# A change to a kernel

A Trainium2 kernel in raw Bass. Each change is traced through the code before it is run; then its result is given, and at the end why.

## The inputs

From the reference program:

~~~python
kernel_name = 'mk_sandwich_d1_jaxref_r4_8b3aa0'
~~~

The reference program's inputs, by name, type and shape:

~~~text
L0_attn_x: float32 [4, 1024, 256]
L0_attn_Wq: float32 [256, 256]
L0_attn_bq: float32 [256]
L0_attn_Wk: float32 [256, 256]
L0_attn_bk: float32 [256]
L0_attn_Wv: float32 [256, 256]
L0_attn_bv: float32 [256]
L0_attn_Wp: float32 [256, 256]
L0_attn_bp: float32 [256]
L0_ffn_w1_w: float32 [1024, 256]
L0_ffn_w1_s: float32 [1024]
L0_ffn_w2_w: float32 [1024, 256]
L0_ffn_w2_s: float32 [1024]
L0_ffn_h1_w: float32 [1024, 1024]
L0_ffn_h1_s: float32 [1024]
L0_ffn_h2_w: float32 [1024, 1024]
L0_ffn_h2_s: float32 [1024]
L0_ffn_w3_w: float32 [256, 1024]
L0_ffn_w3_s: float32 [256]
~~~

## The kernel

This version passes the check below. Parts that the changes do not touch are left out, as marked.

~~~python
from contextlib import ExitStack
from dataclasses import dataclass
import concourse.bass as bass
from concourse import mybir
F32 = mybir.dt.float32
F32R = mybir.dt.float32r
BF16 = mybir.dt.bfloat16
I32 = mybir.dt.int32
ACT = mybir.ActivationFunctionType
ALU = mybir.AluOpType
AX = mybir.AxisListType
P = 128
BATCH, SEQ, DIM = 4, 1024, 256
HEADS, HEAD_DIM = 16, 16
HIDDEN = 1024
TOKENS = BATCH * SEQ
BLK = 512
BLOCKS = TOKENS // BLK
TILES = BLK // P
CT = DIM // P
QK = 2 * CT
HT = HIDDEN // P
QUAD = 4
# ... lines 24 to 39 stand in the diff
W3_AT = H2_AT + HT * HIDDEN
W_ALL = W3_AT + HT * DIM
W_CHUNK = W_ALL // QUADS
# ... lines 43 to 80 left out
def load_tail_y(sp, y_scr, tail_in, b, u):
    y_blk = y_scr.rearrange("(b c a d) t -> b c a d t", b=BATCH, c=CT, d=2 * HEAD_DIM)
    tokens = slice(u * BLK, (u + 1) * BLK)
    for c in range(CT):
        sp.dma_start(tail_in.y[:, c, :], y_blk[b, c, :, 0:HEAD_DIM, tokens]).then_inc(tail_in.y_loaded, 16)
        sp.dma_start(tail_in.sums[:, c, :], y_blk[b, c, :, HEAD_DIM:HEAD_DIM + 1, tokens]
                     .to_broadcast([P // HEAD_DIM, HEAD_DIM, BLK])).then_inc(tail_in.y_loaded, 16)
TAIL_LOADS = 2 * CT
INVERT_PARTS = 4
def invert_sums(dve, tail_in, t, part):
    if part == 0:
        dve.wait_ge(tail_in.y_loaded, 16 * TAIL_LOADS * (t + 1))
    n = CT * BLK // INVERT_PARTS
    sums = tail_in.sums[:, :, :].rearrange("p c t -> p (c t)")[:, part * n:(part + 1) * n]
    dve.reciprocal(sums, sums).then_inc(tail_in.inverted, 1)
def divide_y(dve, tail_in, t):
# ... lines 97 to 124 stand in the diff
        def right(name, shape, dt):
            return until_ffn.enter_context(nc.sbuf_tensor(name, shape, dt, side="right"))
        def sb(name, shape, dt):
            return keep.enter_context(nc.sbuf_tensor(name, shape, dt))
        c = Constants(
            signs=sb("signs", [P, 4, CT, DIM], F32R),
            alpha=sb("alpha", [P, QK], F32),
            bias=sb("bias", [P, QK], F32),
            alpha_row=sb("alpha_row", [P, 2, DIM], F32),
            bias_row=sb("bias_row", [P, 2, DIM], F32),
            out_row=sb("out_row", [P, DIM], F32),
            scales=sb("scales", [P, S_ALL], F32),
            ident=sb("ident", [P, P], F32),
            gather=sb("gather", [P, 2 * CT, 2 * HEADS], BF16),
            eps=sb("eps", [P, 1], F32),
            top_norms=sb("top_norms", [2 * HEADS, BLOCKS], F32),
# ... lines 141 to 153 stand in the diff
        project(nc, x, attn_w, attn_wT, attn_b, attn_b_rows, ffn_s, ffn_s3, c, q_scr, k_scr, v_scr, m_scr, quads)
        W = sb("W", [P, W_ALL], F32R)
        w_bits = sb("w_bits", [P, QUADS], F32)
        tail_in = TailInput(
            y=sb("y", [P, CT, BLK], F32),
            sums=sb("sums", [P, CT, BLK], F32),
            x1=sb("x1_0", [P, TILES, DIM], F32),
            y_stored=[keep.enter_context(nc.semaphore(f"y_stored{u}")) for u in range(2)],
            y_loaded=keep.enter_context(nc.semaphore("y_loaded")),
            inverted=keep.enter_context(nc.semaphore("inverted")),
            y_done=keep.enter_context(nc.semaphore("y_done")),
            x_loaded=[keep.enter_context(nc.semaphore(f"xr_loaded{u}")) for u in range(2)],
        )
        attention(nc, c, q_scr, k_scr, v_scr, m_scr, y_scr, ffn_w, w_scr, W, w_bits, quads, x, tail_in)
        until_ffn.close()
        tail_ffn(nc, x, y_scr, c, W, w_bits, tail_in, out)
def project(nc, x, attn_w, attn_wT, attn_b, attn_b_rows, ffn_s, ffn_s3, const, q_scr, k_scr, v_scr, m_scr, quads):
    signs, alpha, bias, ident, eps, gather = (const.signs, const.alpha, const.bias, const.ident, const.eps,
                                              const.gather)
    ROWS = BATCH * HEADS
    x_blk = x.rearrange("b (h t p) c -> (b h) p t c", p=P, t=TILES)
    q_rows = q_scr.rearrange("s (b c p) t -> s b p c t", p=P, c=CT)
    k_rows = k_scr.rearrange("s (b c p) t -> s b p c t", p=P, c=CT)
    v_rows = v_scr.rearrange("(b q p) s n -> b q p s n", p=P, q=HEADS // QUAD)
    with ExitStack() as ctx:
        def sb(name, shape, dt):
# ... lines 180 to 193 stand in the diff
        product = sb("product", [1, 1], F32)
        warm = sb("warm", [P, 1], F32)
        bound = sb("bound", [1, 1], F32)
        ones = sb("ones", [1, ROWS], F32)
        zeros, shift, shift_stored = quads.zeros, quads.shift, quads.shift_stored
        w_nat = sb("w_nat", [P, QK, DIM], F32)
        w_tr = sb("w_tr", [P, 4, CT, DIM], F32)
        abs_sum = sb("abs_sum", [P, QK], F32)
        abs_tr = sb("abs_tr", [P, 2, CT, DIM], F32)
# ... lines 203 to 207 left out
        xT_ps = ctx.enter_context(nc.psum_tensor("xT_ps", [P, CT, BLK], F32))
        qk_ps = ctx.enter_context(nc.psum_tensor("qk_ps", [P, QK, BLK], F32))
        v_ps = ctx.enter_context(nc.psum_tensor("v_ps", [P, TILES, DIM], F32))
        norm_ps = xT_ps[0:2 * HEADS, 0, :]
        top_ps = xT_ps[0:1, 0, 0:2 * HEADS]
        bound_ps = xT_ps[0:ROWS, 1, 0:1]
# ... lines 214 to 228 left out
        aug_done = sem("aug_done")
        abs_done = sem("abs_done")
# ... lines 231 to 238 stand in the diff
        norms_done = sem("norms_done")
        norms_read = sem("norms_read")
# ... lines 241 to 251 left out
        bound_set = sem("bound_set")
# ... lines 253 to 258 left out
        stored = quads.stored
        block = ctx.enter_context(nc.Block())
        def steps(eng, first, body):
# ... lines 262 to 268 left out
            body(window(0, 0))
            body(window(0, 1))
            with eng.Fori(1, BATCH - 1) as b:
                body(window(b, 0))
                body(window(b, 1))
            for n in range(BLOCKS - 2, BLOCKS + 2):
                body(window(n // 2, n % 2))
        def v_shaped(row):
            return row[:, 0, :].rearrange("p (q j d) -> p q j d", j=QUAD, d=HEAD_DIM).unsqueeze(2)\
                .to_broadcast([P, HEADS // QUAD, TILES, QUAD, HEAD_DIM])
        def is_first(n):
            return isinstance(n, int) and n == 0
        @block.sync
        def _(sp):
            def load(n, u):
# ... lines 284 to 295 stand in the diff
                    if stack_groups:
                        if u == 0:
# ... lines 298 to 312 stand in the diff
                    sp.dma_start(v_rows[b, :, :, TILES * u:TILES * (u + 1), :].rearrange("q p s n -> p q (s n)"),
                                 v_aug[u][:, :, :, :, :].rearrange("p q t j n -> p q (t j n)"))\
                        .then_inc(stored[u], 16)
# ... lines 316 to 325 left out
            for u in range(2):
                sp.wait_ge(norm_done, TILES * (u + 1))
# ... lines 328 to 337 stand in the diff
                dve.wait_ge(x_loaded[u], 16 * (b + 1))
                for t in range(TILES):
                    dve.bn_stats(stats[:, t, :], x_in[u][:, t, :]).then_inc(stats_done, 1)
                dve.wait_ge(stats_done, TILES * (n + 1))
                dve.sem_inc(stats_seen, 1)
                for t in range(TILES):
                    dve.bn_aggr(mean_var[:, t, :], stats[:, t, :]).then_inc(var_done, 1)
            def normalise(b, u, n):
# ... lines 346 to 350 left out
                for t in range(TILES):
                    dve.tensor_scalar(x_norm[u][:, t, :], x_in[u][:, t, :], mean_var[:, t, 0:1],
                                      rstd[:, t:t + 1], ALU.subtract, ALU.mult).then_inc(norm_done, 1)
            def low_of_x(b, u, n):
# ... lines 355 to 366 stand in the diff
                dve.tensor_tensor(v_aug[u][:, :, :, :, 0:HEAD_DIM],
                                  v_ps[:, :, :].rearrange("p t (q j d) -> p q t j d", j=QUAD, d=HEAD_DIM),
                                  v_shaped(const.alpha_row), ALU.mult).then_inc(v_scaled, 1)
            def top_norm(b, u, n):
                dve.wait_ge(norms_done, n + 2)
                dve.tensor_reduce(const.top_norms[:, bass.ds(n, 1)], norm_ps, AX.X, ALU.max)\
                    .then_inc(norms_read, 1)
            def first(b, u, n):
# ... lines 375 to 379 left out
                dve.tensor_reduce(abs_sum[:, :], w_nat[:, :, :], AX.X, ALU.add,
                                  apply_absolute_value=True).then_inc(summed, 1)
                dve.wait_ge(summed, 1)
                dve.tensor_scalar(alpha[:, :], abs_sum[:, :], 1.0 / DIM, None, ALU.mult).then_inc(alpha_done, 1)
                low_of_x(b, u, n)
            def body(blocks):
                if blocks[1]:
                    normalise(*blocks[1])
# ... lines 388 to 394 stand in the diff
                if blocks[1]:
                    low_of_x(*blocks[1])
                if blocks[0] and is_first(blocks[0][2]):
                    dve.wait_ge(alpha_summed, 1)
                    dve.tensor_copy(const.alpha_row[:, :, :], alpha_ps).then_inc(alpha_row_done, 1)
                    dve.wait_ge(alpha_row_done, 1)
                    dve.wait_ge(aug_set, 4)
            steps(dve, first, body)
            dve.wait_ge(norms_read, BLOCKS + 1)
            dve.tensor_reduce(top[:, :], const.top_norms[:, :], AX.X, ALU.max).then_inc(top_done, 1)
            dve.wait_ge(top_turned, 1)
            dve.tensor_reduce(top_qk[:, :], top_ps.rearrange("a (s h) -> a s h", s=2), AX.X,
                              ALU.max).then_inc(top_done, 1)
            dve.wait_ge(top_done, 2)
            dve.tensor_scalar(product[:, :], top_qk[:, 0:1], top_qk[:, 1:2], NORMS_MARGIN, ALU.mult,
                              ALU.mult).then_inc(product_done, 1)
# ... lines 411 to 417 stand in the diff
            pool.memset(ident[:, :], 0.0).then_inc(filled, 1)
            pool.wait_ge(filled, 1)
            pool.affine_select(out=ident[:, :], in_=ident[:, :], compare_op=ALU.not_equal, fill=1.0,
                               base=0, pattern=[[-1, P]], channel_multiplier=1).then_inc(ident_set, 1)
            pool.memset(mean_w[:, :], 1.0 / DIM).then_inc(mean_w_set, 1)
            for u in range(2):
                pool.memset(v_aug[u][:, :, :, :, HEAD_DIM:HEAD_DIM + 1], 1.0).then_inc(aug_set, 1)
                pool.memset(v_aug[u][:, :, :, :, HEAD_DIM + 1:], 0.0).then_inc(aug_set, 1)
            pool.memset(gather[:, :, :], 1.0).then_inc(filled, 1)
            pool.wait_ge(filled, 2)
            pool.affine_select(out=gather[:, :, :], in_=gather[:, :, :], compare_op=ALU.is_ge, fill=0.0,
                               base=0, pattern=[[P, QK], [-HEAD_DIM, 2 * HEADS]],
                               channel_multiplier=1).then_inc(filled, 1)
            pool.wait_ge(filled, 3)
# ... lines 432 to 458 stand in the diff
        @block.scalar
        def _(act):
# ... lines 461 to 463 left out
            def high_of_x(b, u, n):
                act.wait_ge(xT_done, n + 1)
                if not isinstance(n, int) or n >= 2:
                    act.wait_ge(v_done, n - 1)
# ... lines 468 to 474 stand in the diff
                                   scale=alpha[:, m:m + 1]).then_inc(qk_copied, 1)
            def high_of_qk(b, u, n):
# ... lines 477 to 491 stand in the diff
                std_of(b, u, n)
                std_of(0, 1, 1)
# ... lines 494 to 501 left out
            def body(blocks):
                if blocks[0]:
                    copy_qk(*blocks[0], range(0, CT))
                if blocks[1]:
                    high_of_x(*blocks[1])
                if blocks[0]:
# ... lines 508 to 515 stand in the diff
            steps(act, first, body)
            act.wait_ge(product_done, 1)
            act.activation(bound[:, :], product[:, :], ACT.Sqrt).then_inc(root_done, 1)
            act.activation(warm[:, :], eps[:, :], ACT.Exp)
        @block.tensor
        def _(pe):
            def turn_x(b, u, n):
                pe.wait_ge(norm_done, TILES * (n + 1))
                if not is_first(n):
                    pe.wait_ge(lo_done, n)
                    if not isinstance(n, int) or n >= 2:
                        pe.wait_ge(norms_read, n - 1)
# ... lines 528 to 532 left out
            def project_qk(b, u, n, tiles):
# ... lines 534 to 536 left out
                for m in tiles:
                    if not is_first(n):
                        pe.wait_ge(qk_copied, QK * (n - 1) + m + 1)
# ... lines 540 to 564 left out
            def sum_squares(b, u, n):
                pe.wait_ge(square_done, n + 1)
                pe.wait_ge(norms_read, n + 1)
                for m in range(QK):
                    i = pe.matmul(norm_ps, gather[:, m, :], square[u][:, m, :], start=(m == 0), stop=(m == QK - 1))
                i.then_inc(norms_done, 1)
# ... lines 571 to 573 left out
            def body(blocks):
                if blocks[-2]:
                    if blocks[0]:
                        pe.wait_ge(lo_done, blocks[0][2] + 1)
                    sum_squares(*blocks[-2])
                if blocks[0]:
                    project_qk(*blocks[0], range(0, CT))
                if blocks[1]:
                    turn_x(*blocks[1])
                if blocks[0]:
                    project_qk(*blocks[0], range(CT, QK))
                    project_v(*blocks[0])
                    if is_first(blocks[0][2]):
                        pe.wait_ge(filled, 4)
            steps(pe, first, body)
            pe.wait_ge(top_done, 1)
            pe.transpose(top_ps, top[:, :], ident[0:2 * HEADS, 0:2 * HEADS]).then_inc(top_turned, 1)
            pe.wait_ge(root_done, 1)
            pe.wait_ge(bound_set, 2)
            pe.matmul(bound_ps, ones[:, :], bound[:, :], start=True, stop=True).then_inc(bound_spread, 1)
def attention(nc, const, q_scr, k_scr, v_scr, m_scr, y_scr, ffn_w, w_scr, W, w_bits, quads, x, tail_in):
    m_rows = m_scr.rearrange("s h (i p) -> (h i) s p", p=P)
    q_st, k_st, v_st, loaded, stored = quads.q, quads.k, quads.v, quads.loaded, quads.stored
    with ExitStack() as ctx:
        def sb(name, shape, dt):
            return ctx.enter_context(nc.sbuf_tensor(name, shape, dt))
# ... lines 600 to 612 stand in the diff
        mx_m_loaded = sem("mx_m_loaded")
        scored = sem("scored")
        probs_ready = sem("probs_ready")
        pv_done = sem("pv_done")
        y_copied = sem("y_copied")
        y_stored = tail_in.y_stored
# ... lines 619 to 626 left out
        mx_split = sem("mx_split")
        mx_stored = sem("mx_stored")
# ... lines 629 to 653 stand in the diff
            def body(h, last):
                for u in range(2):
                    g = 2 * h + u
                    sp.wait_ge(y_copied, 2 * (g + 1) + 1)
# ... lines 658 to 664 stand in the diff
                        sp.dma_start(W[:, bass.ds((g + 1) * W_CHUNK, W_CHUNK)].bitcast(F32),
                                     w_scr[:, bass.ds((g + 1) * W_CHUNK, W_CHUNK)]).then_inc(w_loaded, 16)
                        if not last:
                            to_scratch(g + 2)
            load_quad(sp, q_scr, k_scr, v_scr, quads, 1, 1)
# ... lines 670 to 676 stand in the diff
            with sp.Fori(0, QUADS // 2 - 1) as h:
                body(h, False)
            for u in range(2):
                sp.wait_ge(y_stored[u], 16 * (QUADS // 2))
            load_tail_y(sp, y_scr, tail_in, 0, 0)
            sp.dma_start(tail_in.x1[:, :, :], x_by_block(x)[0]).then_inc(tail_in.x_loaded[0], 16)
            body(QUADS // 2 - 1, True)
        @block.gpsimd
        def _(pool):
            pool.sem_inc(y_copied, 1)
            pool.sem_inc(low_bits_done, 1)
            for s in (mx_turned, mx_split, mx_reduced):
                pool.sem_inc(s, 1)
            pool.sem_inc(mx_stored, 16)
            for u in range(2):
                pool.sem_inc(y_stored[u], 16)
        @block.tensor
        def _(pe):
            wide = pe.value_load(const.wide_range[:, :], min_val=0, max_val=1)
            with pe.If(wide):
                with pe.Fori(0, QUADS) as g:
                    pe.wait_ge(mx_loaded, 16 * 12 * (g + 1))
                    for a in range(N):
# ... lines 700 to 762 stand in the diff
            wide = dve.value_load(const.wide_range[:, :], min_val=0, max_val=1)
            with dve.If(wide):
                with dve.Fori(0, QUADS) as g:
# ... lines 766 to 783 stand in the diff
                    dve.wait_ge(low_bits_done, 2 * g + 1)
                    dve.wait_ge(w_loaded, 16 * (g + 1))
                    dve.tensor_scalar(low_bits[:, :], W[:, bass.ds(g * W_CHUNK, W_CHUNK)].bitcast(I32), LOW_BITS,
                                      None, ALU.bitwise_and).then_inc(low_bits_done, 1)
                    dve.wait_ge(low_bits_done, 2 * g + 2)
                    dve.tensor_reduce(w_bits[:, bass.ds(g, 1)], low_bits[:, :], AX.X, ALU.max)\
# ... lines 790 to 796 stand in the diff
                pair(h)
            for part in range(INVERT_PARTS):
                invert_sums(dve, tail_in, 0, part)
            divide_y(dve, tail_in, 0)
            pair(QUADS // 2 - 1)
def tail_ffn(nc, x, y_scr, const, W, w_bits, tail_in, out):
    signs, scales, ident, eps = const.signs, const.scales, const.ident, const.eps
    y, x_loaded, y_done = tail_in.y, tail_in.x_loaded, tail_in.y_done
    x_blk = x_by_block(x)
    o_blk = x_by_block(out)
    with ExitStack() as ctx:
        def sb(name, shape, dt):
            return ctx.enter_context(nc.sbuf_tensor(name, shape, dt))
        def sem(name):
            return ctx.enter_context(nc.semaphore(name))
        x1 = [tail_in.x1, sb("x1_1", [P, TILES, DIM], F32)]
        zn = sb("zn", [P, TILES, DIM], F32)
# ... lines 814 to 827 left out
        bank = [ctx.enter_context(nc.psum_tensor(f"ffn_ps{a}", [P, BLK], F32)) for a in range(BANKS)]
        side = ctx.enter_context(nc.psum_tensor("side_ps", [P, CT, BLK], F32))
# ... lines 830 to 833 left out
        def is_first(n):
            return isinstance(n, int) and n == 0
# ... lines 836 to 898 left out
        def _(sp):
# ... lines 900 to 916 left out
            for u in range(2):
                sp.wait_ge(tail_in.y_stored[u], 16 * (QUADS // 2 + 1))
# ... lines 919 to 1001 left out
        def _(act):
# ... lines 1003 to 1005 left out
            def high_of_y(t):
                act.wait_ge(y_done, t + 1)
                act.wait_ge(proj_done, t)
                act.activation(y_hi[:, :, :], y[:, :, :], ACT.Copy).then_inc(y_hi_done, 1)
            def high_of_x1(t):
                act.wait_ge(x2T_done, t + 1)
                act.activation(x2_hi[:, :, :], side[:, :, :], ACT.Copy).then_inc(x2_hi_done, 1)
            def high_of_hidden(i, n):
                act.wait_ge(prod_done, HT * i + n + 1)
                act.activation(h_hi[0][:, n, :], hid[n % 3][:, :], ACT.Copy).then_inc(hi1_done, 1)
            def gelu(i, layer, n):
# ... lines 1017 to 1019 left out
                done = 3 * HT * i + HT * (layer + 1) + n
                act.wait_ge(h_lo_done, done - 2)
# ... lines 1022 to 1051 left out
            high_of_y(0)
            act.activation(warm_sqrt[:, :], eps[:, :], ACT.Sqrt)
            ln_std(ln_z(0))
            ln_std(ln_x1(0))
            high_of_x1(0)
            blocks(act, step, end)
        @block.vector
        def _(dve):
            def ln_stats(n, src):
                for a in range(TILES):
                    dve.bn_stats(stats[:, a, :], src[:, a, :]).then_inc(ln_stats_done, 1)
                dve.wait_ge(ln_stats_done, TILES * (n + 1))
                dve.sem_inc(ln_stats_seen, 1)
                for a in range(TILES):
                    dve.bn_aggr(mean_var[:, a, :], stats[:, a, :]).then_inc(ln_var_done, 1)
            def ln_norm(n, dst, src, done):
# ... lines 1068 to 1070 left out
                for a in range(TILES):
                    dve.tensor_scalar(dst[:, a, :], src[:, a, :], mean_var[:, a, 0:1], rstd[:, a:a + 1],
                                      ALU.subtract, ALU.mult).then_inc(done, 1)
            def low_of_y(t):
                dve.wait_ge(y_hi_done, t + 1)
                dve.tensor_tensor(y_lo[:, :, :], y[:, :, :], y_hi[:, :, :].bitcast(F32),
                                  ALU.subtract).then_inc(y_lo_done, 1)
            def residual(t, b, u):
# ... lines 1079 to 1082 left out
                dve.tensor_tensor(zn[:, :, :], side_t, row_by_tile(const.alpha_row[:, 1, :], TILES),
                                  ALU.mult).then_inc(z_scaled, 1)
# ... lines 1085 to 1096 left out
            def low_of_x1(t):
                dve.wait_ge(x2_hi_done, t + 1)
                dve.tensor_tensor(x2_lo[:, :, :], side[:, :, :], x2_hi[:, :, :].bitcast(F32),
                                  ALU.subtract).then_inc(x2_lo_done, 1)
# ... lines 1101 to 1117 left out
            def low_of_hidden(i, layer, n):
# ... lines 1119 to 1123 left out
                dve.tensor_tensor(h_lo[a][:, n, :], hid[n % 3][:, :], h_hi[a][:, n, :].bitcast(F32),
                                  ALU.subtract).then_inc(h_lo_done, 1)
# ... lines 1126 to 1129 left out
            def step(i, u, ahead, behind):
                t = i + 1
                for n in range(HT):
# ... lines 1133 to 1135 left out
                    dve.scalar_tensor_tensor(hid[n % 3][:, :], bank_of(2 * n + 1)[:, :],
                                             scales[:, S2_AT + n:S2_AT + n + 1], gate[n % 3][:, :],
                                             ALU.mult, ALU.mult).then_inc(prod_done, 1)
# ... lines 1139 to 1146 left out
                for layer in (1, 2):
                    for n in range(HT):
# ... lines 1149 to 1151 left out
                        if layer == 1 and ahead:
                            if n < INVERT_PARTS // 2:
                                invert_sums(dve, tail_in, t, INVERT_PARTS // 2 + n)
                            elif n == INVERT_PARTS // 2:
                                divide_y(dve, tail_in, t)
                            elif n == 5:
# ... lines 1158 to 1164 left out
            dve.tensor_reduce(top_row_bits[:, :], w_bits[:, :], AX.X, ALU.max).then_inc(bits_done, 1)
            low_of_y(0)
            dve.wait_ge(bits_turned, 1)
            dve.tensor_reduce(top_bits[:, :], bits_ps, AX.X, ALU.max).then_inc(bits_done, 1)
            dve.wait_ge(bits_done, 2)
            dve.tensor_scalar(any_low[:, :], top_bits[:, :], 0.0, None, ALU.is_gt).then_inc(bits_done, 1)
            residual(0, 0, 0)
            low_of_x1(0)
            blocks(dve, step, lambda: finish_out(BLOCKS - 1, (BLOCKS - 1) % 2))
def kernel(L0_attn_x, L0_attn_Wq, L0_attn_bq, L0_attn_Wk, L0_attn_bk, L0_attn_Wv, L0_attn_bv, L0_attn_Wp,
           L0_attn_bp, L0_ffn_w1_w, L0_ffn_w1_s, L0_ffn_w2_w, L0_ffn_w2_s, L0_ffn_h1_w, L0_ffn_h1_s,
           L0_ffn_h2_w, L0_ffn_h2_s, L0_ffn_w3_w, L0_ffn_w3_s):
    import numpy as np
    import concourse.bacc as bacc
    from concourse.bass_utils import run_bass_kernel_spmd
    def rows(a):
# ... lines 1181 to 1185 left out
    arrays = {
        "x": np.asarray(L0_attn_x),
        "attn_w": rows(np.concatenate(attn[:2])),
        "attn_wT": np.stack([rows(a.T) for a in attn], axis=1),
        "attn_b": np.concatenate(attn_b[:2]).reshape(-1, P).T,
        "attn_b_rows": np.stack(attn_b[2:]),
        "ffn_w": np.concatenate([rows(a.T).reshape(P, -1) for a in ffn], axis=1),
# ... lines 1193 to 1203 left out
~~~

## The check

Each version is built for the chip and then run in the instruction-level simulator with its race detector on. The run must end, and the outputs must be finite and agree with the reference within bounds. A version can fail by a data race, a semaphore race, a deadlock, NaN or inf, wrong values, a read of memory that it has not written, or a refusal by the build. The simulator fills memory that was never written with NaN and refuses most reads of bytes that still belong to an earlier tile.

## Change 1, to the kernel above

~~~diff
--- before.py
+++ after.py
@@ -24,16 +24,19 @@
 QUADS = BATCH * HEADS // QUAD
 ST = SEQ // P
 QROWS = QUAD * HEAD_DIM
-STACK = 6 * HEAD_DIM
-STACK_M = STACK + 3
+HALF = 64
+PAIRS = QUAD // 2
+STACK = 3 * HEAD_DIM
+STACK_M = STACK + 2
+ONES_FROM = 32
 EPS = 1e-5
 SCALE = HEAD_DIM ** -0.5
 HEADROOM, BOUND_LIMIT = 40, 60
 NORMS_LIMIT = (BOUND_LIMIT / SCALE) ** 2
 NORMS_MARGIN = 1.05
 LOW_BITS = 0xFFF
-Q_PART = [0, 0, 1, 1, 0, 2]
-K_PART = [0, 1, 0, 1, 2, 0]
+Q_PART = [0, 1, 0]
+K_PART = [0, 0, 1]
 W1_AT, W2_AT = 0, CT * HIDDEN
 H1_AT = 2 * CT * HIDDEN
 H2_AT = H1_AT + HT * HIDDEN
@@ -97,28 +100,30 @@
     dve.wait_ge(tail_in.inverted, INVERT_PARTS * (t + 1))
     dve.tensor_tensor(tail_in.y[:, :, :], tail_in.y[:, :, :], tail_in.sums[:, :, :], ALU.mult)\
         .then_inc(tail_in.y_done, 1)
-def load_stacks(sp, q_scr, k_scr, q, k, g, done, groups=range(6)):
+def load_stacks(sp, q_scr, k_scr, q, k, g, done, groups=range(3)):
     for i in groups:
-        at = slice(i * HEAD_DIM, (i + 1) * HEAD_DIM)
-        for st, scr, s in ((q, q_scr, Q_PART[i]), (k, k_scr, K_PART[i])):
-            sp.dma_start(st[at, :, :], scr[s, bass.ds(g * QROWS, QROWS), :]
-                         .rearrange("(j d) t -> d j t", d=HEAD_DIM)).then_inc(done, 16)
+        for hh in range(2):
+            at = slice(hh * HALF + i * HEAD_DIM, hh * HALF + (i + 1) * HEAD_DIM)
+            for st, scr, s in ((q, q_scr, Q_PART[i]), (k, k_scr, K_PART[i])):
+                sp.dma_start(st[at, :, :].bitcast(F32), scr[s, bass.ds(g * QROWS, QROWS), :]
+                             .rearrange("(j h d) t -> h d j t", h=2, d=HEAD_DIM)[hh]).then_inc(done, 16)
 def load_v(sp, v_scr, quads, g, u):
     sp.dma_start(quads.v[u][:, :, :], v_scr[bass.ds(g * P, P), :, :]).then_inc(quads.loaded[u], 16)
 def load_quad(sp, q_scr, k_scr, v_scr, quads, g, u):
     load_stacks(sp, q_scr, k_scr, quads.q[u], quads.k[u], g, quads.loaded[u])
     load_v(sp, v_scr, quads, g, u)
-QUAD_LOADS = 6 * 2 + 1
-STORES = 3 * 2 + 1
+BOUND_SETS = 2 + 2 * 2 * 2
+QUAD_LOADS = 3 * 2 * 2 + 1
+STORES = 2 * 2 + 1
 def layer(nc, x, attn_w, attn_wT, attn_b, attn_b_rows, ffn_w, ffn_s, ffn_s3, out):
     dram = {}
     def scratch(name, shape, dt):
         dram[name] = nc.dram_tensor(name, shape, dt, kind="Internal").ap()
         return dram[name]
-    q_scr = scratch("q_scr", (3, BATCH * DIM, SEQ), BF16)
-    k_scr = scratch("k_scr", (3, BATCH * DIM, SEQ), BF16)
+    q_scr = scratch("q_scr", (2, BATCH * DIM, SEQ), F32)
+    k_scr = scratch("k_scr", (2, BATCH * DIM, SEQ), F32)
     v_scr = scratch("v_scr", (QUADS * P, ST, P), F32)
-    m_scr = scratch("m_scr", (3, BATCH * HEADS, SEQ), BF16)
+    m_scr = scratch("m_scr", (2, BATCH * HEADS, SEQ), F32)
     y_scr = scratch("y_scr", (QUADS * P, SEQ), F32)
     w_scr = scratch("w_scr", (P, W_ALL), F32)
     with ExitStack() as keep, ExitStack() as until_ffn:
@@ -141,13 +146,13 @@
             wide_range=sb("wide_range", [1, 1], I32),
         )
         quads = Quads(
-            q=[right(f"q_st{u}", [STACK_M, QUAD, SEQ], BF16) for u in range(2)],
-            k=[right(f"k_st{u}", [STACK_M, QUAD, SEQ], BF16) for u in range(2)],
+            q=[right(f"q_st{u}", [P, PAIRS, SEQ], F32R) for u in range(2)],
+            k=[right(f"k_st{u}", [P, PAIRS, SEQ], F32R) for u in range(2)],
             v=[right(f"v_st{u}", [P, ST, P], F32) for u in range(2)],
             loaded=[keep.enter_context(nc.semaphore(f"quad_loaded{u}")) for u in range(2)],
             m_loaded=[keep.enter_context(nc.semaphore(f"m_loaded{u}")) for u in range(2)],
-            zeros=right("zeros", [BATCH * HEADS, SEQ], BF16),
-            shift=right("shift", [BATCH * HEADS, SEQ], BF16),
+            zeros=right("zeros", [BATCH * HEADS, SEQ], F32R),
+            shift=right("shift", [BATCH * HEADS, SEQ], F32R),
             shift_stored=keep.enter_context(nc.semaphore("shift_stored")),
             stored=[keep.enter_context(nc.semaphore(f"stored{u}")) for u in range(2)],
         )
@@ -180,14 +185,13 @@
             return ctx.enter_context(nc.sbuf_tensor(name, shape, dt))
         def sem(name):
             return ctx.enter_context(nc.semaphore(name))
-        part = [[sb(f"part{s}{u}", [P, QK, BLK], BF16) for u in range(2)] for s in range(3)]
+        part = [[sb(f"part{s}{u}", [P, QK, BLK], F32R) for u in range(2)] for s in range(2)]
         v_aug = [sb(f"v_aug{u}", [P, HEADS // QUAD, TILES, QUAD, 2 * HEAD_DIM], F32) for u in range(2)]
         x_in = [sb(f"x_in{u}", [P, TILES, DIM], F32) for u in range(2)]
         x_norm = [sb(f"x_norm{u}", [P, TILES, DIM], F32) for u in range(2)]
         x_hi = [sb(f"x_hi{u}", [P, CT, BLK], F32R) for u in range(2)]
         x_lo = [sb(f"x_lo{u}", [P, CT, BLK], F32R) for u in range(2)]
         qk = [sb(f"qk{u}", [P, QK, BLK], F32) for u in range(2)]
-        rest = [sb(f"rest{u}", [P, QK, BLK], F32) for u in range(2)]
         square = [sb(f"square{u}", [P, QK, BLK], BF16) for u in range(2)]
         top = sb("top_of_blocks", [2 * HEADS, 1], F32)
         top_qk = sb("top_qk", [1, 2], F32)
@@ -231,8 +235,6 @@
         alpha_summed = sem("alpha_summed")
         alpha_row_done = sem("alpha_row_done")
         high_done = sem("high_done")
-        rest_done = sem("rest_done")
-        mid_done = sem("mid_done")
         low_done = sem("low_done")
         aug_set = sem("aug_set")
         square_done = sem("square_done")
@@ -284,12 +286,14 @@
                 sp.dma_start(x_in[u][:, :, :], x_blk[n]).then_inc(x_loaded[u], 16)
             def store_shift():
                 sp.wait_ge(shift_done, 1)
-                sp.wait_ge(bound_set, 6)
+                sp.wait_ge(bound_set, BOUND_SETS)
                 for u in range(2):
-                    sp.dma_start(quads.q[u][STACK:STACK + 1, :, :],
-                                 shift[u * QUAD:(u + 1) * QUAD, :]).then_inc(quads.m_loaded[u], 16)
-                for s, src in enumerate((shift, zeros, zeros)):
-                    sp.dma_start(m_scr[s], src[:, :]).then_inc(shift_stored, 16)
+                    for hh in range(2):
+                        at = hh * HALF + STACK
+                        sp.dma_start(quads.q[u][at:at + 1, :, :].bitcast(F32),
+                                     shift[hh * PAIRS:(hh + 1) * PAIRS, :].bitcast(F32)).then_inc(quads.m_loaded[u], 16)
+                for s, src in enumerate((shift, zeros)):
+                    sp.dma_start(m_scr[s], src[:, :].bitcast(F32)).then_inc(shift_stored, 16)
             def body(b, loads, stack_groups=None):
                 for u in range(2):
                     n = 2 * b + u
@@ -298,15 +302,16 @@
                             for w in range(2):
                                 sp.wait_ge(stored[w], 16 * (STORES * b + 1))
                             load_v(sp, v_scr, quads, 0, 0)
+                            sp.wait_ge(bound_set, BOUND_SETS)
                         load_stacks(sp, q_scr, k_scr, quads.q[0], quads.k[0], 0, quads.loaded[0], stack_groups[u])
-                    for s, (done, credit) in enumerate(((high_done, 0), (mid_done, 0), (low_done, 1))):
+                    for s, (done, credit) in enumerate(((high_done, 0), (low_done, 1))):
                         if s == 1 and loads:
                             sp.wait_ge(norm_done, TILES * (n + 3))
                             load(n + 4, u)
                         sp.wait_ge(done, credit + n + 1)
                         for scr, m in ((q_rows, 0), (k_rows, CT)):
                             sp.dma_start(scr[s, b, :, :, u * BLK:(u + 1) * BLK],
-                                         part[s][u][:, m:m + CT, :]).then_inc(stored[u], 16)
+                                         part[s][u][:, m:m + CT, :].bitcast(F32)).then_inc(stored[u], 16)
                     if isinstance(n, int) and n == BLOCKS - 1:
                         store_shift()
                     sp.wait_ge(aug_done, n + 1)
@@ -328,10 +333,10 @@
                 load(2 + u, u)
             with sp.Fori(0, BATCH - 2) as b:
                 body(b, True)
-            body(BATCH - 2, False, (range(0, 3), range(3, 6)))
+            body(BATCH - 2, False, (range(0, 2), range(2, 3)))
             body(BATCH - 1, False)
             for u in range(2):
-                sp.wait_ge(quads.m_loaded[u], 16)
+                sp.wait_ge(quads.m_loaded[u], 16 * 2)
         @block.vector
         def _(dve):
             def statistics(b, u, n):
@@ -355,12 +360,11 @@
                 dve.wait_ge(hi_done, n + 1)
                 dve.tensor_tensor(x_lo[u][:, :, :], xT_ps[:, :, :], x_hi[u][:, :, :].bitcast(F32),
                                   ALU.subtract).then_inc(lo_done, 1)
-            def rest_of_qk(b, u, n):
+            def low_of_qk(b, u, n):
                 dve.wait_ge(high_done, n + 1)
-                if not is_first(n):
-                    dve.wait_ge(low_done, n)
-                dve.tensor_tensor(rest[u][:, :, :], qk[u][:, :, :], part[0][u][:, :, :],
-                                  ALU.subtract).then_inc(rest_done, 1)
+                dve.wait_ge(stored[u], 16 * (STORES * b + 1))
+                dve.tensor_tensor(part[1][u][:, :, :], qk[u][:, :, :], part[0][u][:, :, :].bitcast(F32),
+                                  ALU.subtract).then_inc(low_done, 1)
             def scale_v(b, u, n):
                 dve.wait_ge(v_done, n + 1)
                 dve.wait_ge(stored[u], 16 * (STORES * b + 1))
@@ -388,7 +392,7 @@
                 if blocks[-2]:
                     top_norm(*blocks[-2])
                 if blocks[-1]:
-                    rest_of_qk(*blocks[-1])
+                    low_of_qk(*blocks[-1])
                     scale_v(*blocks[-1])
                 if blocks[2]:
                     statistics(*blocks[2])
@@ -411,7 +415,7 @@
             dve.wait_ge(product_done, 1)
             dve.tensor_scalar(const.wide_range[:, :], product[:, :], NORMS_LIMIT, None, ALU.is_gt)
             dve.wait_ge(bound_spread, 1)
-            dve.tensor_scalar(shift[:, :], zeros[:, :], bound_ps, HEADROOM / SCALE, ALU.subtract,
+            dve.tensor_scalar(shift[:, :], zeros[:, :].bitcast(F32), bound_ps, HEADROOM / SCALE, ALU.subtract,
                               ALU.add).then_inc(shift_done, 1)
         @block.gpsimd
         def _(pool):
@@ -432,27 +436,25 @@
             pool.affine_select(out=gather[:, :, :], in_=gather[:, :, :], compare_op=ALU.is_ge, fill=0.0,
                                base=HEAD_DIM - 1, pattern=[[-P, QK], [HEAD_DIM, 2 * HEADS]],
                                channel_multiplier=-1).then_inc(filled, 1)
-            for s in (low_done, rest_done, norms_done, norms_read):
+            for s in (low_done, norms_done, norms_read):
                 pool.sem_inc(s, 1)
             for u in range(2):
                 pool.sem_inc(stored[u], 16)
             pool.memset(ones[:, :], 1.0).then_inc(bound_set, 1)
-            pool.memset(zeros[:, :], 0.0).then_inc(bound_set, 1)
+            pool.memset(zeros[:, :].bitcast(F32), 0.0).then_inc(bound_set, 1)
             pool.wait_ge(bound_set, 2)
             for u in range(2):
-                pool.memset(quads.k[u][STACK:STACK_M, :, :], 1.0).then_inc(bound_set, 1)
-                pool.wait_ge(bound_set, 3 + 2 * u)
-                pool.memset(quads.q[u][STACK:STACK_M, :, :], 0.0).then_inc(bound_set, 1)
-                pool.wait_ge(bound_set, 4 + 2 * u)
+                for hh in range(2):
+                    rows = slice(hh * HALF + ONES_FROM, hh * HALF + STACK_M)
+                    pool.memset(quads.k[u][rows, :, :].bitcast(F32), 1.0).then_inc(bound_set, 1)
+                    pool.wait_ge(bound_set, 3 + 4 * u + 2 * hh)
+                    pool.memset(quads.q[u][rows, :, :].bitcast(F32), 0.0).then_inc(bound_set, 1)
+                    pool.wait_ge(bound_set, 4 + 4 * u + 2 * hh)
             pool.wait_ge(small_loaded, 16 * 5)
             pool.wait_ge(aug_set, 4)
             with pool.Fori(0, BATCH) as b:
                 for u in range(2):
                     n = 2 * b + u
-                    pool.wait_ge(mid_done, n + 1)
-                    pool.wait_ge(stored[u], 16 * (STORES * b + 1))
-                    pool.tensor_tensor(part[2][u][:, :, :], rest[u][:, :, :], part[1][u][:, :, :],
-                                       ALU.subtract).then_inc(low_done, 1)
                     pool.wait_ge(v_scaled, n + 1)
                     pool.tensor_tensor(v_aug[u][:, :, :, :, 0:HEAD_DIM], v_aug[u][:, :, :, :, 0:HEAD_DIM],
                                        v_shaped(const.bias_row), ALU.add).then_inc(aug_done, 1)
@@ -468,7 +470,7 @@
                 act.activation(x_hi[u][:, :, :], xT_ps[:, :, :], ACT.Copy).then_inc(hi_done, 1)
             def copy_qk(b, u, n, tiles):
                 if not is_first(n):
-                    act.wait_ge(rest_done, n)
+                    act.wait_ge(low_done, n)
                 for m in tiles:
                     act.wait_ge(qk_done, QK * n + m + 1)
                     act.activation(qk[u][:, m, :], qk_ps[:, m, :], ACT.Identity, bias=bias[:, m:m + 1],
@@ -477,15 +479,10 @@
                 act.wait_ge(qk_copied, QK * (n + 1))
                 act.wait_ge(stored[u], 16 * (STORES * b + 1))
                 act.activation(part[0][u][:, :, :], qk[u][:, :, :], ACT.Copy).then_inc(high_done, 1)
-            def mid_of_qk(b, u, n):
-                act.wait_ge(rest_done, n + 2)
-                act.wait_ge(stored[u], 16 * (STORES * b + 1))
-                act.activation(part[1][u][:, :, :], rest[u][:, :, :], ACT.Copy).then_inc(mid_done, 1)
             def squares(b, u, n):
                 if not is_first(n):
                     act.wait_ge(norms_done, n)
-                act.wait_ge(high_done, n + 1)
-                act.activation(square[u][:, :, :], part[0][u][:, :, :], ACT.Square).then_inc(square_done, 1)
+                act.activation(square[u][:, :, :], qk[u][:, :, :], ACT.Square).then_inc(square_done, 1)
             def first(b, u, n):
                 act.wait_ge(eps_set, 1)
                 act.activation(warm[:, :], eps[:, :], ACT.Sqrt)
@@ -508,8 +505,6 @@
                     copy_qk(*blocks[0], range(CT, QK))
                 if blocks[2]:
                     std_of(*blocks[2])
-                if blocks[-1]:
-                    mid_of_qk(*blocks[-1])
                 if blocks[0]:
                     high_of_qk(*blocks[0])
                     squares(*blocks[0])
@@ -600,13 +595,14 @@
         def sem(name):
             return ctx.enter_context(nc.semaphore(name))
         N = QUAD * ST
-        probs = [[sb(f"probs{w}{j}", [P, SEQ], F32) for j in range(QUAD)] for w in range(2)]
+        GROUPS = 2 * ST
+        probs = [[sb(f"probs{w}{pp}", [P, 2, BLK], F32) for pp in range(PAIRS)] for w in range(2)]
         y_sb = [sb(f"y_sb{u}", [P, SEQ], F32) for u in range(2)]
         low_bits = sb("low_bits", [P, W_CHUNK], I32)
         row_top = sb("row_top", [P, N], F32)
-        neg = [sb(f"neg{s}", [N, P], F32) for s in range(3)]
-        m_part = sb("m_part", [N, 3, P], BF16)
-        s_ps = [ctx.enter_context(nc.psum_tensor(f"s_ps{i}", [P, SEQ], F32)) for i in range(3)]
+        neg = sb("neg", [N, P], F32)
+        m_part = sb("m_part", [N, 2, P], F32R)
+        s_ps = [ctx.enter_context(nc.psum_tensor(f"s_ps{i}", [P, 2, BLK], F32)) for i in range(3)]
         y_ps = ctx.enter_context(nc.psum_tensor("y_ps", [P, SEQ], F32))
         turned_ps = y_ps[0:N, 0:P]
         m_loaded = quads.m_loaded
@@ -629,25 +625,26 @@
         block = ctx.enter_context(nc.Block())
         @block.sync
         def _(sp):
+            def load_shift(g, u, done):
+                for hh in range(2):
+                    at = hh * HALF + STACK
+                    sp.dma_start(q_st[u][at:at + 2, :, :].bitcast(F32), m_scr[:, bass.ds(g * QUAD, QUAD), :]
+                                 .rearrange("s (j h) t -> h s j t", h=2)[hh]).then_inc(done, 16)
             wide = sp.value_load(const.wide_range[:, :], min_val=0, max_val=1)
             with sp.If(wide):
                 for u in range(2):
                     sp.wait_ge(stored[u], 16 * (STORES * BATCH + 1))
-                sp.wait_ge(quads.shift_stored, 48)
+                sp.wait_ge(quads.shift_stored, 32)
                 sp.wait_ge(loaded[0], 16 * QUAD_LOADS)
                 with sp.Fori(0, QUADS) as g:
                     sp.wait_ge(mx_turned, g + 1)
                     load_stacks(sp, q_scr, k_scr, q_st[0], k_st[0], g, mx_loaded)
-                    sp.wait_ge(mx_split, 6 * (g + 1) + 1)
-                    sp.dma_start(m_rows[bass.ds(g * N, N), :, :], m_part[:, :, :]).then_inc(mx_stored, 16)
+                    sp.wait_ge(mx_split, 3 * (g + 1) + 1)
+                    sp.dma_start(m_rows[bass.ds(g * N, N), :, :], m_part[:, :, :].bitcast(F32)).then_inc(mx_stored, 16)
                 sp.wait_ge(mx_stored, 16 * (QUADS + 1))
                 load_stacks(sp, q_scr, k_scr, q_st[0], k_st[0], 0, mx_loaded)
                 for u in range(2):
-                    sp.dma_start(q_st[u][STACK:STACK_M, :, :],
-                                 m_scr[:, u * QUAD:(u + 1) * QUAD, :]).then_inc(mx_m_loaded, 16)
-            def load_shift(g, u):
-                sp.dma_start(q_st[u][STACK:STACK_M, :, :],
-                             m_scr[:, bass.ds(g * QUAD, QUAD), :]).then_inc(m_loaded[u], 16)
+                    load_shift(u, u, mx_m_loaded)
             def to_scratch(g):
                 sp.dma_start(w_scr[:, bass.ds(g * W_CHUNK, W_CHUNK)],
                              ffn_w[:, bass.ds(g * W_CHUNK, W_CHUNK)]).then_inc(w_in_scr, 16)
@@ -658,7 +655,7 @@
                     sp.dma_start(y_scr[bass.ds(g * P, P), :], y_sb[u][:, :]).then_inc(y_stored[u], 16)
                     if not last:
                         load_quad(sp, q_scr, k_scr, v_scr, quads, g + 2, u)
-                        load_shift(g + 2, u)
+                        load_shift(g + 2, u, m_loaded[u])
                     if not (last and u):
                         sp.wait_ge(w_in_scr, 16 * (g + 2))
                         sp.sem_inc(w_seen, 1)
@@ -670,7 +667,7 @@
             to_scratch(0)
             for u in range(2):
                 sp.wait_ge(stored[u], 16 * (STORES * BATCH + 1))
-            sp.wait_ge(quads.shift_stored, 48)
+            sp.wait_ge(quads.shift_stored, 32)
             sp.wait_ge(w_in_scr, 16)
             sp.dma_start(W[:, 0:W_CHUNK].bitcast(F32), w_scr[:, 0:W_CHUNK]).then_inc(w_loaded, 16)
             to_scratch(1)
@@ -700,63 +697,65 @@
                         j, t = divmod(a, ST)
                         pe.wait_ge(mx_reduced, g * N + max(a - 2, 0) + 1)
                         for h in range(2):
-                            i = pe.matmul(s_ps[a % 3][:, h * BLK:(h + 1) * BLK],
-                                          q_st[0][0:STACK, j, t * P:(t + 1) * P],
-                                          k_st[0][0:STACK, j, h * BLK:(h + 1) * BLK], start=True, stop=True)
+                            rows = slice((j % 2) * HALF, (j % 2) * HALF + STACK)
+                            i = pe.matmul(s_ps[a % 3][:, h, :], q_st[0][rows, j // 2, t * P:(t + 1) * P],
+                                          k_st[0][rows, j // 2, h * BLK:(h + 1) * BLK], start=True, stop=True)
                         i.then_inc(mx_scored, 1)
                     pe.wait_ge(mx_reduced, (g + 1) * N + 1)
-                    pe.wait_ge(mx_split, 6 * g + 1)
+                    pe.wait_ge(mx_split, 3 * g + 1)
                     pe.transpose(turned_ps, row_top[:, :], const.ident[:, :]).then_inc(mx_turned, 1)
                 pe.wait_ge(mx_loaded, 16 * 12 * (QUADS + 1))
-                pe.wait_ge(mx_m_loaded, 16 * 2)
-                pe.wait_ge(mx_split, 6 * QUADS + 1)
-            def pv(g, u, s, tb):
-                pe.wait_ge(probs_ready, 3 + g * N + QUAD * (s + 1))
+                pe.wait_ge(mx_m_loaded, 16 * 4)
+                pe.wait_ge(mx_split, 3 * QUADS + 1)
+            def scores(g, u, a):
+                tb, s, pp = a // (ST * PAIRS), a // PAIRS % ST, a % PAIRS
+                pe.wait_ge(probs_ready, g * N + a + 1)
+                for hh in range(2):
+                    rows = slice(hh * HALF, hh * HALF + STACK_M)
+                    i = pe.matmul(s_ps[a % 3][:, hh, :], k_st[u][rows, pp, s * P:(s + 1) * P],
+                                  q_st[u][rows, pp, tb * BLK:(tb + 1) * BLK], start=True, stop=True)
+                i.then_inc(scored, 1)
+            def pv(g, u, m):
+                tb, s = divmod(m, ST)
+                pe.wait_ge(probs_ready, 3 + g * N + PAIRS * (m + 1))
                 for j in range(QUAD):
                     i = pe.matmul(y_ps[32 * j:32 * (j + 1), tb * BLK:(tb + 1) * BLK],
                                   v_st[u][:, s, 32 * j:32 * (j + 1)],
-                                  probs[s % 2][j][:, tb * BLK:(tb + 1) * BLK],
+                                  probs[m % 2][j // 2][:, j % 2, :],
                                   start=(s == 0), stop=(s == ST - 1), tile_position=(0, 32 * j))
                 i.then_inc(pv_done, 1)
             def quad(h, u, start):
                 g = 2 * h + u
                 pe.wait_ge(loaded[u], 16 * QUAD_LOADS * (h + 1))
-                pe.wait_ge(m_loaded[u], 16 * (h + 1))
-                for s in range(ST):
-                    for j in range(QUAD):
-                        a = s * QUAD + j
-                        pe.wait_ge(probs_ready, g * N + ((2, 3, 1)[a] if a < 3 else a + 1))
-                        for tb in range(2):
-                            i = pe.matmul(s_ps[a % 3][:, tb * BLK:(tb + 1) * BLK],
-                                          k_st[u][:, j, s * P:(s + 1) * P],
-                                          q_st[u][:, j, tb * BLK:(tb + 1) * BLK], start=True, stop=True)
-                        i.then_inc(scored, 1)
-                        if j % 2 and s:
-                            if s == 1 and not start:
-                                pe.wait_ge(y_copied, 2 * g + j // 2)
-                            pv(g, u, s - 1, j // 2)
-                        elif j % 2 and not start:
-                            pv(g - 1, 1 - u, ST - 1, j // 2)
+                pe.wait_ge(m_loaded[u], 16 * 2 * (h + 1))
+                for m in range(GROUPS):
+                    scores(g, u, 2 * m)
+                    scores(g, u, 2 * m + 1)
+                    if m:
+                        if (m - 1) % ST == 0 and not (start and m == 1):
+                            pe.wait_ge(y_copied, 2 * g + (m - 1) // ST)
+                        pv(g, u, m - 1)
+                    elif not start:
+                        pv(g - 1, 1 - u, GROUPS - 1)
             quad(0, 0, True)
             quad(0, 1, False)
             with pe.Fori(1, QUADS // 2) as h:
                 quad(h, 0, False)
                 quad(h, 1, False)
-            pv(QUADS - 1, 1, ST - 1, 0)
-            pv(QUADS - 1, 1, ST - 1, 1)
+            pv(QUADS - 1, 1, GROUPS - 1)
         @block.scalar
         def _(act):
-            act.sem_inc(pv_done, 4)
+            act.sem_inc(pv_done, 2)
             act.sem_inc(probs_ready, 3)
             with act.Fori(0, QUADS // 2) as h:
                 for u in range(2):
                     g = 2 * h + u
-                    for s in range(ST):
-                        act.wait_ge(pv_done, 2 * (g * ST + s + 1))
-                        for j in range(QUAD):
-                            a = s * QUAD + j
+                    for m in range(GROUPS):
+                        act.wait_ge(pv_done, g * GROUPS + m + 1)
+                        for pp in range(PAIRS):
+                            a = m * PAIRS + pp
                             act.wait_ge(scored, g * N + a + 1)
-                            act.activation(probs[s % 2][j][:, :], s_ps[a % 3][:, :], ACT.Exp,
+                            act.activation(probs[m % 2][pp][:, :, :], s_ps[a % 3][:, :, :], ACT.Exp,
                                            scale=SCALE).then_inc(probs_ready, 1)
         @block.vector
         def _(dve):
@@ -766,18 +765,16 @@
                     dve.wait_ge(mx_turned, g + 1)
                     for a in range(N):
                         dve.wait_ge(mx_scored, g * N + a + 1)
-                        dve.tensor_reduce(row_top[:, a:a + 1], s_ps[a % 3][:, :], AX.X,
+                        dve.tensor_reduce(row_top[:, a:a + 1], s_ps[a % 3][:, :, :].rearrange("p h t -> p (h t)"), AX.X,
                                           ALU.max).then_inc(mx_reduced, 1)
                     dve.wait_ge(mx_turned, g + 2)
                     dve.wait_ge(mx_stored, 16 * (g + 1))
-                    dve.tensor_scalar(neg[0][:, :], turned_ps, -1.0, None, ALU.mult).then_inc(mx_split, 1)
-                    for s in range(3):
-                        dve.wait_ge(mx_split, 6 * g + 2 * s + 2)
-                        dve.tensor_copy(m_part[:, s, :], neg[s][:, :]).then_inc(mx_split, 1)
-                        if s < 2:
-                            dve.wait_ge(mx_split, 6 * g + 2 * s + 3)
-                            dve.tensor_tensor(neg[s + 1][:, :], neg[s][:, :], m_part[:, s, :],
-                                              ALU.subtract).then_inc(mx_split, 1)
+                    dve.tensor_scalar(neg[:, :], turned_ps, -1.0, None, ALU.mult).then_inc(mx_split, 1)
+                    dve.wait_ge(mx_split, 3 * g + 2)
+                    dve.tensor_copy(m_part[:, 0, :], neg[:, :]).then_inc(mx_split, 1)
+                    dve.wait_ge(mx_split, 3 * g + 3)
+                    dve.tensor_tensor(m_part[:, 1, :], neg[:, :], m_part[:, 0, :].bitcast(F32),
+                                      ALU.subtract).then_inc(mx_split, 1)
             def pair(h):
                 for u in range(2):
                     g = 2 * h + u
@@ -790,7 +787,7 @@
                         .then_inc(low_bits_done, 1)
                     dve.wait_ge(y_stored[u], 16 * (h + 1))
                     for tb in range(2):
-                        dve.wait_ge(pv_done, 4 + 2 * (g + 1) * ST - 1 + tb)
+                        dve.wait_ge(pv_done, 2 + g * GROUPS + (tb + 1) * ST)
                         dve.tensor_copy(y_sb[u][:, tb * BLK:(tb + 1) * BLK],
                                         y_ps[:, tb * BLK:(tb + 1) * BLK]).then_inc(y_copied, 1)
             with dve.Fori(0, QUADS // 2 - 1) as h:
~~~

### Trace

1. Hunks in order.
- Constants: HALF=64, PAIRS=2, STACK=48, STACK_M=50, ONES_FROM=32, three part pairs.
- `load_stacks`: per-half DMAs. BOUND_SETS=10, QUAD_LOADS=13, STORES=5. Scratch becomes two F32 parts.
- Quads: `q`/`k` become [128,2,1024] F32R, `zeros`/`shift` F32R.
- Projection buffers: `part` 2x2 F32R, `rest` gone, `rest_done`/`mid_done` gone.
- Sync in `project`: `store_shift`, `body`, `m_loaded` wait of 32.
- Vector: `low_of_qk`. Pool: memsets at partitions 32 and 96, subtraction removed. Scalar: `copy_qk`, `squares`, `mid_of_qk` removed.
- Attention: `probs`, `neg`, `m_part`, `s_ps` shapes; sync shift loads; tensor `scores`/`pv`/`quad`; scalar exp loop; vector split and `pv_done` waits.

2. Space. Per partition, each `q`/`k` was 4·1024·2 = 8 KiB and is 2·1024·4 = 8 KiB. `zeros`+`shift` grow 4 KiB. `part` goes from 24 to 32 KiB, `rest` frees 16 KiB, so projection shrinks by 4 KiB. `probs` drops from 32 to 16 KiB. In PSUM, three `s_ps` of 4 KiB plus `y_ps` of 4 KiB make 16 KiB, all eight banks, as before.

3. Do the pool memsets destroy loaded rows? `rows` is 32..49 and 96..113, covering group 2's rows 32..47. `sp.wait_ge(bound_set, BOUND_SETS)` precedes the first `load_stacks`. Increments are 2 + 8 = 10, and the chain waits 3,4,5,...,10 match one by one. Rows 48 and 49 of `k` stay 1.0; `q` gets the shift at 48 and 0 at 49. Rows 50..63 are never read, since the matmuls take `hh*HALF : hh*HALF+STACK_M`.

4. DMA counts. `load_stacks` issues 3·2·2 = 12, plus `load_v` = 13 = QUAD_LOADS, and `16 * 12` for `mx_loaded` still holds. Groups `range(0,2)` and `range(2,3)` cover all three. `m_loaded[u]` gets 32 in `store_shift`, then 32 per `load_shift`; the tensor wait `16 * 2 * (h + 1)` fits. `shift_stored` gets 2·16 = 32. Head order: "(j h d)" gives head 2j+h, matching `probs[m % 2][j // 2][:, j % 2, :]`. All rows of `shift` come from the same spread bound, so the slice `hh*PAIRS` holds correct values.

5. Projection stores. Each block stores 2·2 + 1 = 5 DMAs. `low_of_qk` waits `stored[u]` at 16(5b+1) before writing `part[1][u]`; all of block n-2's stores are counted there. `part[0][u]` is rewritten by `high_of_qk(n+2)` after a `stored` value that includes the low store, which itself followed `low_done`. The low read is therefore finished.

6. Could `low_done` be short by one? Pool gives credit 1. `copy_qk(n)` waits for n, meaning low(n-2) is complete. Sync waits 1+n+1, meaning low(n). At n=1 the wait of 1 is the credit's; low(0) waits `stored[0]` at 16, whose credit pool issues after the `low_done` credit, so the credit comes first.

7. `squares` dropped the `high_done` wait and now reads `qk[u]`. `high_of_qk` just before it on the same engine waits `qk_copied` at QK*(n+1), which covers the read. The rewrite by `copy_qk(n+2)` follows `qk_done`, and the tensor engine ran `sum_squares(n)` with its `square_done` wait before `project_qk(n+2)`. This pair is ordered.

8. `mid_of_qk` took its `rest_done` and `stored` waits with it; nothing that remains relies on `rest`. Pool's subtraction held `mid_done` and `stored`; its remaining add waits `v_scaled`, and `scale_v` has its own `stored` wait.

9. Operand legality. Score matmuls start at partitions 0 and 64, each 50 rows, and write separate banks `s_ps[a % 3][:, 0, :]` and `[:, 1, :]`. The Trainium skill's PSUM page forbids different row tiles in the same bank at the same time; within one `a` the banks differ. Start partition 64 is one of the row positions the tensor page allows.

10. `probs` reuse. Scalar waits `pv_done` at g·16+m+1 with credit 2, so pv m-2 is complete before `probs[m % 2]` is rewritten. At g=0, m=2 this needs 3, i.e. pv(0). Vector waits 2+16g+8(tb+1): the eight groups of a half. `y_copied` has credit 1: tb 0 waits 2g = 1+2(g-1)+1, tb 1 waits 2g+1 = 1+2(g-1)+2. Both are exact.

11. `s_ps` reuse within a quad. `probs_ready` starts at 3. `scores(g,u,a)` waits g·32+a+1, so g·32+a-2 exps are complete, i.e. local exps up to a-3. For a=3, exp 0 is complete, and slot 0 is free. For a=17, exp 14 is complete, slot 2. Inside a quad this is right.

12. Is it right across a quad boundary? Both sides index `s_ps[a % 3]` with local `a`, and N = 32 is not a multiple of 3. In quad 0, a=29 uses slot 2, a=30 slot 0, a=31 slot 1. Quad 1's a=0 uses slot 0, so it needs exp 30: `probs_ready` = 3+31 = 34. The printed wait is 32+0+1 = 33, which proves only exps 0..29. For a=1, slot 1 needs exp 31, value 35; the wait is 34. For a=2, slot 2 needs exp 29, value 33; the wait is 35, enough. The removed line `(2, 3, 1)[a] if a < 3 else a + 1` carried exactly the values 34, 35, 33.

13. Does another wait cover it? The last group of quad 0 issues scores 30 and 31 (waits 31 and 32), then `pv(0,0,14)`, waiting 3+2·15 = 33: exps 0..29. Next come `loaded[1]` and `m_loaded[1]`, which concern quad 1's DMAs and no exp of quad 0. `pv(g - 1, 1 - u, GROUPS - 1)`, whose wait 3+32 = 35 would cover exp 31, is issued only after scores 0 and 1. The `y_copied` wait comes at m=1. Nothing orders exp 30's read before `scores(1,1,0)` writes.

14. The write lands in both banks of `s_ps[0]` while the scalar engine may still be reading them: exp 30 must only be unfinished, and it is the next exp after 29. The PSUM page makes such a same-bank overlap an error. It recurs at all 15 quad boundaries, and a=1 has the same gap. No hang follows, since the waits are looser than needed.

15. Remaining attention places. The `mx_split` sequence per quad is 3 increments with waits 3g+2, 3g+3, 3(g+1)+1, consistent. The wide branch keeps its own `mx_reduced` wait structure.

16. Weighing: projection, loads and counts hold. The unordered reuse of `s_ps` at the first quad boundary is structural, and a race detector should report it on essentially any schedule. The lesser risk is a builder objection to the F32R row-tiled matmuls, which no printed line shows. The forecast is a data race in attention, between exp of a=30 (or 31) and the next quad's score matmul.

Verdict before the run: it fails with a data race (chance of passing: 4 in 100).

### Result

The version failed with a data race.

~~~text
PsumBankConflict: PSUM bank conflict (core 0): PE WRITE(s_ps0) and the earlier Activation READ(s_ps0) both use PSUM bank 0, partitions 0-31, and nothing orders them: the earlier instruction is Activation instruction #101 and engine PE is only synchronized with Activation instructions through #100.
Prior Instruction I-2658 : ACT Activation wait:S[scored]>=R[Activation_tmp_2655] out=[dt.float32@probs10_set:[[1024, 128], [1, 1024]]] in=[dt.float32@s_ps0_set:[[1024, 128], [1, 1024]], 0, 0.25, 0] func=ActivationFunctionType.Exp  update:S[probs_ready]++1
Current Instruction I-1761 :  PE Matmult wait:S[probs_ready]>=33 out=[dt.float32@s_ps0_set:[[1024, 128], [1, 512]]] in=[dt.float32r@q_st1_set:[[2048, 50], [1, 512]], dt.float32r@k_st1_set:[[2048, 50], [1, 128]]] start_tensor_calc=True stop_tensor_calc=True tile_size=(64, 128) tile_position=(0, 0) 
~~~

## Trying a fix

Step 12 found this: `probs_ready>=33` is quad 1's `a=0`, writing `s_ps0` from `q_st1`. The unordered Activation #101, writing `probs10`, is `a=30`. The repair must restore waits 34, 35, 33 at quad starts; the wide branch already waits for every reduction.

~~~diff
--- before.py
+++ after.py
@@ -710,5 +710,5 @@
             def scores(g, u, a):
                 tb, s, pp = a // (ST * PAIRS), a // PAIRS % ST, a % PAIRS
-                pe.wait_ge(probs_ready, g * N + a + 1)
+                pe.wait_ge(probs_ready, g * N + ((2, 3, 1)[a] if a < 3 else a + 1))
                 for hh in range(2):
                     rows = slice(hh * HALF, hh * HALF + STACK_M)
~~~

Quad 1's first two scores now wait for exps 30 and 31, and its third for exp 29. No cycle appears: exp 31 needs `pv_done` 16, reached by pv 13, which is queued before the boundary; at quad 0 the credit of 3 suffices. The main risk is a fault hidden later in attention or the tail, or wrong values from the two-part F32R split, but the printed counts agree. Chance of passing: 88 in 100.

The patched version failed with a data race.

~~~text
RaceCondition: Single-core race (core 0)
WRITE(h_hi0) without proper synchronization with prior op READ(y_sb1) that updates y_stored1 to 144, but this WRITE only waited on y_stored1 >= 128. The prior op is SDMA packets on HWDGE queue of SP (qSPDynamicHW) engines 0,1,2,3,4,5,6,7,8,9,10,11,12,13,14,15 (#350 on engine 0).
Prior Instruction I-1374 :  SP DMACopy wait:S[y_copied]>=33 out=[dt.float32@y_scr_set+1966080:[[1024, 128], [1, 1024]]] in=[dt.float32@y_sb1_set:[[1024, 128], [1, 1024]]] queue=qSPDynamicHW mode=Copy oob_is_err=True cce_op=AluOpType.bypass single_packet=False ant_dge_precooked=True  update:S[y_stored1]+=16
Current Instruction I-7497 : ACT Activation wait:S[prod_done]>=3 out=[dt.float32r@h_hi0_set+1024:[[4096, 128], [1, 512]]] in=[dt.float32@hid2_set:[[512, 128], [1, 512]], 0, 1, 0] func=ActivationFunctionType.Copy  update:S[hi1_done]++1
~~~

### A second try, on top of the first

The first fault is gone; one that it hid now shows. The unordered read of `y_sb1` is the last quad's store, I-1374, whose wait `y_copied>=33` is `2 * (15 + 1) + 1`. It raises `y_stored1` to 144: 16 of credit plus eight stores. Before the tail only 128 is awaited, in `pair` and before `load_tail_y`; the full `16 * (QUADS // 2 + 1)` is awaited by the tail's sync engine alone. The change cut `probs` from 32 to 16 KiB, so `y_sb`, allocated next, moved down; likely this put it under `h_hi0`, which the scalar engine writes. The repair must finish both stores before those buffers are reused. Waiting at the end of attention covers `y_sb0` and every tail writer.

~~~diff
--- before.py
+++ after.py
@@ -679,4 +679,6 @@
             sp.dma_start(tail_in.x1[:, :, :], x_by_block(x)[0]).then_inc(tail_in.x_loaded[0], 16)
             body(QUADS // 2 - 1, True)
+            for u in range(2):
+                sp.wait_ge(y_stored[u], 16 * (QUADS // 2 + 1))
         @block.gpsimd
         def _(pool):
~~~

Both semaphores reach exactly 144, from stores that sync has already issued, so the waits cannot deadlock. They protect the tail only if leaving the block joins the engines; attention's reads of `wide_range`, whose write raises no semaphore, already rely on that. Remaining risks are another moved buffer overlapping in the tail, or wrong values, since the run has not reached the output comparison. Chance of passing: 86 in 100.

The patched version passed the check.

The run confirms that the 144 waits end the `y_sb1` race, and the outputs agree; the patched version was not run on a chip. The patch orders more than needed: every engine's start of `tail_ffn` now waits for the last `y_sb` stores, including tail work that may not touch those bytes. "Awaited by the tail's sync engine alone" holds for the printed lines; left-out lines are unseen. The allocation of `h_hi0` is among the left-out lines, so only the second message shows that it lies on bytes of `y_sb1`, and that the smaller `probs` brought this about is inferred.

## Why change 1 failed

For the scores, the deciding rule is in the code's arithmetic: the semaphore value must cover the last reader of the slot. `a % 3` restarts each quad while N = 32 is not a multiple of 3; before the change the term `(2, 3, 1)[a] if a < 3 else a + 1` allowed for that. A chip would be harmed: PE could overwrite scores before exp 30 has read them. The PSUM page of the Trainium skill also makes a TensorE write beside a ScalarE read of one bank and quadrant a `PSUM_COLLISION`, with wrong data for the reader.

For `y_sb`, the rule is that a store may still be reading its source after it is issued, so a compute engine's write to those bytes has to be ordered after that read. Before the change no such wait is printed on the scalar engine; likely the larger `probs` kept `y_sb` away from the early tail writes. On a chip, `y_scr` could receive hidden activations in place of attention output.

The trace in hindsight. The first forecast was right. Step 12 decided it, and step 13 ruled out the other waits.

The trace is incomplete: step 2 compares only sizes and never asks which attention buffers the `tail_ffn` buffers now lie over, and no step looks at who waits for the last `y_stored` increments. The run of the first try showed that gap. The recount holds for 10 `bound_set` increments, 13 loads, 5 stores, 34/35/33, and 15 boundaries.

Step 16's doubt about a builder objection to the F32R row-tiled matmuls is settled: the build gave a program, and the first message prints one at `tile_size=(64, 128)`. Step 14's gap at a=1 has no message of its own; the patched version closes it with 35.

To carry over. When a loop that rotates buffers by a local index modulo the slot count is rewritten, check whether the trip count is a multiple of the slot count. If it is not, compute the wait for the first uses after each restart from the last reader of each slot in the previous trip. When a buffer changes size, those allocated after it can move: check that every access to them that may still be in flight, a store's read included, is ordered before the reuse of their bytes.
